# Four residual GroupNorm convolutions, three with generated depthwise taps, one binarized

A Trainium2 kernel in raw Bass, and a series of changes to it. Each change is traced through the code, then its result is given.

For each sample, `y` holds the whole image in SBUF and four layers add their convolutions to it, 24 duos of four group rows per layer, taken as 6 turns of 4 slots. The scalar engine writes normalized activations (or signs, in the dense layer) into `ring`; `pool` adds the fp16 remainder in depthwise layers, and DMAs from `sp` and `pool` copy neighbouring image rows into the two slots of `halo`. The tensor engine sums center, side and edge products of a duo in PSUM `acc`, even duos in `acc[:, 0]` and odd ones in `acc[:, 1]`. The vector engine adds the sums to `y`, collects statistics for the next layer and builds the weights, using banks of `acc[:, 0]` as scratch. Semaphores with running counts order the engines and the DMAs: `acc_full` and `acc_free` for PSUM, `high_ready` and `low_ready` for `ring`, `halo_copied` and `halo_wrapped` for `halo`; several of them start with a credit.

## The inputs

The reference program's inputs, by name, type and shape:

~~~text
x: float32 [8, 32, 384, 384]
L0_conv_w1: float32 [32, 128]
L0_conv_b1: float32 [128]
L0_conv_w2: float32 [128, 288]
L0_conv_b2: float32 [288]
L1_conv_W: float32 [32, 32, 3, 3]
L2_conv_w1: float32 [32, 128]
L2_conv_b1: float32 [128]
L2_conv_w2: float32 [128, 288]
L2_conv_b2: float32 [288]
L3_conv_w1: float32 [32, 128]
L3_conv_b1: float32 [128]
L3_conv_w2: float32 [128, 288]
L3_conv_b2: float32 [288]
~~~

## The kernel

This version passes the check below.

~~~python
from contextlib import ExitStack
import numpy as np
import concourse.bass as bass
from concourse import mybir
from concourse.alu_op_type import AluOpType as ALU
ACT = mybir.ActivationFunctionType
AX = mybir.AxisListType
F32 = mybir.dt.float32
F16 = mybir.dt.float16
B, C, H, W = 8, 32, 384, 384
HID = 128
TAPS = 9
S = 2
R = 4
CH = 16
P = S * CH * R
HV = C // CH
G = H // R
WS = W // S
DG = 4
BG = 2
BANKS = DG // BG
NB = BG * WS
DUOS = G // DG
SLOTS = 4
HALO_SLOTS = 2
TURNS = DUOS // SLOTS
RG = SLOTS * DG
WP = WS + 2
LAYERS = 4
DENSE = 1
DEPTHWISE = [0, 2, 3]
GN_EPS = 1e-5
X_SCALE = 64.0
W_SCALE = 1024.0
STORE_LAG = 4
LOAD_LAG = 5
AHEAD = TURNS
AHEAD_LAYER = 2
CHUNKS = AHEAD * BANKS * HV
AHEAD_LAG = 4
AHEAD_STAT_LAG = 1
STAT_LAG = 4
EDGE_COPIES = 6
WRAP_COPIES = 3
CENTER, SIDES, EDGES = range(3)
def shape_constants():
    p = np.arange(P)
    parity, ch, row = p // (CH * R), p // R % CH, p % R
    pair = ((ch[:, None] // 2) == (ch[None, :] // 2)).astype(np.float32) / (2 * R * S)
    same = (ch[:, None] == np.arange(CH)[None, :]).astype(np.float32)
    use = np.zeros((P, 3, S, R, 3, 3), np.float32)
    for q in p:
        for s_out in range(S):
            for r_out in range(R):
                def enter(kind, y, x):
                    dy, dx = y - r_out, x - s_out
                    if abs(dy) <= 1 and abs(dx) <= 1:
                        use[q, kind, s_out, r_out, dy + 1, dx + 1] = 1.0
                enter(CENTER, row[q], parity[q])
                if s_out != parity[q]:
                    enter(SIDES, row[q], -1 if parity[q] else S)
                y = -1 if row[q] % 2 == 0 else R
                if row[q] < 2:
                    enter(EDGES, y, parity[q])
                elif s_out != parity[q]:
                    enter(EDGES, y, -1 if parity[q] else S)
    return np.concatenate([pair, same, use.reshape(P, -1)], axis=1).astype(np.float32)
C_SAME = P
C_USE = C_SAME + CH
C_ALL = C_USE + 3 * S * R * TAPS
def halo_value(s, layer, j, k):
    per_turn = EDGE_COPIES * SLOTS // HALO_SLOTS
    upto = EDGE_COPIES * (k // HALO_SLOTS + 1)
    return (s * (LAYERS * TURNS * per_turn) + j * per_turn + (layer * TURNS * per_turn + upto + per_turn)) * 16
def wrap_value(s, layer, j):
    return (s * (LAYERS * TURNS) + j + (layer * TURNS + 1)) * (WRAP_COPIES * 16)
class Step:
    def __init__(self, j, k, i):
        self.j, self.k, self.i = j, k, i
    def lagged(self, lag):
        if self.i is not None and not 0 <= self.i - lag < DUOS:
            return None
        return self.j + (self.k - lag) // SLOTS, (self.k - lag) % SLOTS
def steps(eng, lag, peeled_end=0, drain=True):
    peeled = -(-lag // SLOTS)
    for i in range(peeled * SLOTS):
        yield Step(i // SLOTS, i % SLOTS, i)
    with eng.Fori(peeled, TURNS - peeled_end) as j:
        for k in range(SLOTS):
            yield Step(j, k, None)
    for i in range((TURNS - peeled_end) * SLOTS, DUOS + (lag if drain else 0)):
        yield Step(i // SLOTS, i % SLOTS, i)
def for_samples(eng, body):
    with eng.Fori(0, B - 1) as s:
        body(s, False)
    body(B - 1, True)
def conv_preact_kernel(nc, x, w1, b1, w2, b2, w_dense, consts, out):
    ctx = ExitStack()
    with ctx:
        def sb(name, shape, dt):
            return ctx.enter_context(nc.sbuf_tensor(name, shape, dt))
        def sem(name):
            return ctx.enter_context(nc.semaphore(name))
        y = sb("y", [P, HV, G, WS], F32)
        ring = sb("ring", [P, 2, HV, RG, WP], F16)
        halo = sb("halo", [P, HALO_SLOTS, 2, HV, DG, WP], F16)
        zero_row = sb("zero_row", [S * CH, 2, HV, WP], F16)
        xn = sb("xn", [P, HV, DG * WS], F32)
        w_split = sb("w_split", [P, HV, 2, 3, P], F16)
        w_signs = sb("w_signs", [P, HV, HV, 3, P], F16)
        cst = sb("cst", [P, C_ALL], F32)
        w1_sb = sb("w1_sb", [P, 3, HV, HID], F32)
        w2_sb = sb("w2_sb", [HID, 3, C * TAPS], F32)
        b1_sb = sb("b1_sb", [HID, 3], F32)
        b2_sb = sb("b2_sb", [P, 3, HV, TAPS], F32)
        stats = sb("stats", [P, HV, G // BG, 6], F32)
        ahead = sb("ahead", [P, NB], F32)
        ahead_stats = sb("ahead_stats", [P, HV, AHEAD * BANKS, 6], F32)
        agg = sb("agg", [P, HV, 2], F32)
        dev = sb("dev", [P, HV], F32)
        spread = sb("spread", [P, HV], F32)
        var = sb("var", [P, HV], F32)
        std = sb("std", [P, HV], F32)
        rstd = sb("rstd", [P, HV], F32)
        newton = sb("newton", [P, HV], F32)
        x_mul = sb("x_mul", [P, HV], F32)
        x_add = sb("x_add", [P, HV], F32)
        neg_mean = sb("neg_mean", [P, HV], F32)
        pooled = sb("pooled", [P, HV], F32)
        hidden = sb("hidden", [HID, P], F32)
        taps = sb("taps", [P, HV, TAPS], F32)
        tap_max = sb("tap_max", [P, HV], F32)
        tap_inv = sb("tap_inv", [P, HV], F32)
        out_mul = sb("out_mul", [P, HV], F32)
        parts = sb("parts", [P, HV, 2, TAPS], F16)
        by_place = sb("by_place", [P, HV, 2, 3 * S * R], F32)
        acc = ctx.enter_context(nc.psum_tensor("acc", [P, 2, HV, BANKS, 512], F32))
        dense_raw = [xn[:, 0, v * C * TAPS:(v + 1) * C * TAPS] for v in range(HV)]
        stage = xn[:, 1, 0:C * TAPS]
        ps_mean = acc[:, 0, 0, 0, 504:504 + HV]
        ps_var = acc[:, 0, 0, 1, 504:504 + HV]
        ps_hidden = acc[:, 0, 1, 0, 504:505]
        ps_taps = acc[:, 0, 1, 1, 0:C * TAPS]
        picked = acc[:, 0, 0, 0, 0:C * TAPS].rearrange("p (v c t) -> p v c t", v=HV, t=TAPS)
        masked = [acc[:, 0, h, 1 - h, 0:2 * 3 * S * R * TAPS].rearrange("p (a n t) -> p a n t", a=2, t=TAPS)
                  for h in range(HV)]
        pair_avg = cst[:, 0:P]
        same_ch = cst[:, C_SAME:C_USE]
        use = cst[:, C_USE:C_ALL].rearrange("p (k s n) -> p k s n", k=3, s=S)
        def replicas():
            for s in range(S):
                for r in range(R):
                    first = s * CH * R + r
                    yield slice(first, first + (CH - 1) * R + 1, R)
        params_in = sem("params_in")
        dense_in = [sem(f"dense_in{v}") for v in range(HV)]
        cleared = sem("cleared")
        setup_chain = sem("setup_chain")
        dense_ready = sem("dense_ready")
        duo_stats = sem("duo_stats")
        chain = sem("chain")
        loaded = [sem(f"loaded{k}") for k in range(SLOTS)]
        stored = [sem(f"stored{k}") for k in range(SLOTS)]
        ahead_in = sem("ahead_in")
        ahead_used = sem("ahead_used")
        agg_ready = sem("agg_ready")
        mean_ready = sem("mean_ready")
        spread_ready = sem("spread_ready")
        group_var_ready = sem("group_var_ready")
        var_ready = sem("var_ready")
        std_ready = sem("std_ready")
        affine_ready = sem("affine_ready")
        pooled_ready = sem("pooled_ready")
        hidden_sum_ready = sem("hidden_sum_ready")
        hidden_ready = sem("hidden_ready")
        taps_ready = sem("taps_ready")
        weights_ready = sem("weights_ready")
        xn_ready = sem("xn_ready")
        high_ready = [sem(f"high_ready{h}") for h in range(HV)]
        low_ready = [sem(f"low_ready{h}") for h in range(HV)]
        halo_copied = [sem(f"halo_copied{k}") for k in range(HALO_SLOTS)]
        acc_full = [[sem(f"acc_full{k}{h}") for h in range(HV)] for k in range(SLOTS)]
        halo_wrapped = {0: sem("halo_wrapped_above"), SLOTS - 1: sem("halo_wrapped_below")}
        wrap_below_seen = sem("wrap_below_seen")
        ring_released = [acc_full[k][HV - 1] for k in range(SLOTS)]
        acc_free = [[sem(f"acc_free{q}{h}") for h in range(HV)] for q in range(2)]
        wait_carrier = sem("wait_carrier")
        def settle(eng):
            eng.sem_inc(wait_carrier, 1)
        credited = [*(x for pair in acc_full + acc_free for x in pair), *low_ready, wrap_below_seen, ahead_used]
        def duo_count(s, layer, j, k):
            return s * (LAYERS * DUOS) + j * SLOTS + (layer * DUOS + k)
        def split_count(s, layer, j, k):
            return s * (len(DEPTHWISE) * DUOS) + j * SLOTS + (DEPTHWISE.index(layer) * DUOS + k + 1)
        def slot_uses(s, layer, j):
            return s * (LAYERS * TURNS) + j + (layer * TURNS + 1)
        def seen_count(s, layer, j):
            return s * (LAYERS * (TURNS - 1)) + j + (layer * (TURNS - 1) + 1)
        def acc_uses(s, layer, j, k):
            return s * (LAYERS * DUOS // 2) + j * (SLOTS // 2) + (layer * DUOS // 2 + k // 2 + 1)
        def chunks_before(s, j, k):
            return s * CHUNKS + j * SLOTS + k
        def duo_rows(j, k):
            return y[:, :, bass.ds(j * RG + k * DG, DG), :]
        def wait_halo_free(eng, s, layer, j, k):
            before = (k - HALO_SLOTS) % SLOTS
            eng.wait_ge(ring_released[before], slot_uses(s, layer, j) + (0 if k < HALO_SLOTS else 1))
            settle(eng)
        def copy_edge(eng, layer, k, below, g, ng, src):
            done = halo_wrapped[k] if (below, g, ng) in ((0, 0, 1), (1, DG - 1, 1)) else halo_copied[k % HALO_SLOTS]
            tile = halo[:, k % HALO_SLOTS].rearrange("p a v g w -> p (a v) (g w)")
            held = ring[:].rearrange("p a v g w -> p (a v) (g w)")
            zeros = zero_row[:].rearrange("p a v w -> p (a v) w")
            nv = HV if layer == DENSE else 2 * HV
            row = 0 if below else R - 1
            for part0, n, place, shift in ((0, S * CH, below, 0), (0, CH, 2 + below, -1), (CH, CH, 2 + below, 1)):
                size = ng * WP - abs(shift)
                at = slice(part0 * R + place, (part0 + n - 1) * R + place + 1, R)
                from_at = slice(part0 * R + row, (part0 + n - 1) * R + row + 1, R)
                d0, s0 = max(shift, 0), max(-shift, 0)
                dst = tile[at, 0:nv, g * WP + d0:g * WP + d0 + size]
                if src is None:
                    from_ = zeros[0:n, 0:nv, s0:s0 + size]
                else:
                    from_ = held[from_at, 0:nv, src * WP + s0:src * WP + s0 + size]
                eng.dma_start(dst, from_).then_inc(done, 16)
        block = ctx.enter_context(nc.Block())
        @block.sync
        def _(sp):
            def load(s, j, k):
                sp.dma_start(duo_rows(j, k), x[s, :, :, bass.ds(j * RG + k * DG, DG), :]).then_inc(loaded[k], 16)
            for i in range(SLOTS):
                load(0, 0, i)
            with sp.Fori(1, TURNS) as j:
                for k in range(SLOTS):
                    sp.wait_ge(loaded[k], j * 16)
                    load(0, j, k)
            def copy_halo(s, layer, j, k):
                wait_halo_free(sp, s, layer, j, k)
                for below in (0, 1):
                    g0, ng = (1, DG - 1) if not below and k == 0 else (0, DG - (below and k == SLOTS - 1))
                    copy_edge(sp, layer, k, below, g0, ng, k * DG + g0 + (1 if below else -1))
            def sample(s, last):
                for layer in range(LAYERS):
                    final = layer == LAYERS - 1
                    looks_ahead = layer == AHEAD_LAYER and not last
                    lag = AHEAD_LAG if looks_ahead else 1 if not final else STORE_LAG if last else LOAD_LAG
                    for step in steps(sp, lag):
                        made = step.lagged(0)
                        if made:
                            if layer == DENSE:
                                for h in range(HV):
                                    sp.wait_ge(high_ready[h], duo_count(s, layer, *made) + 1)
                                    settle(sp)
                            else:
                                for h in range(HV):
                                    sp.wait_ge(low_ready[h], split_count(s, layer, *made) + 1)
                                    settle(sp)
                        target = step.lagged(1)
                        if target:
                            copy_halo(s, layer, *target)
                        chunk = step.lagged(AHEAD_LAG) if looks_ahead else None
                        if chunk:
                            j, k = chunk
                            sp.wait_ge(ahead_used, chunks_before(s, j, k) + 1)
                            settle(sp)
                            first = (DUOS - AHEAD) * DG + j * DG + (k // HV) * BG
                            sp.dma_start(ahead[:], x[s + 1, :, k % HV, bass.ds(first, BG), :]
                                         .rearrange("p g w -> p (g w)")).then_inc(ahead_in, 16)
                        done = step.lagged(STORE_LAG) if final else None
                        if done:
                            j, k = done
                            for h in range(HV):
                                sp.wait_ge(acc_free[k % 2][h], acc_uses(s, layer, j, k) + 1)
                                settle(sp)
                            sp.dma_start(out[s, :, :, bass.ds(j * RG + k * DG, DG), :], duo_rows(j, k))\
                                .then_inc(stored[k], 16)
                        gone = step.lagged(LOAD_LAG) if final and not last else None
                        if gone:
                            j, k = gone
                            sp.wait_ge(stored[k], (s * TURNS + j + 1) * 16)
                            settle(sp)
                            sp.wait_ge(loaded[k], (s * TURNS + j + TURNS) * 16)
                            settle(sp)
                            load(s + 1, j, k)
            sp.wait_ge(cleared, 2)
            for_samples(sp, sample)
            for k in range(SLOTS):
                sp.wait_ge(stored[k], B * TURNS * 16)
        @block.gpsimd
        def _(pool):
            for start in credited:
                pool.sem_inc(start, 1)
            for start in halo_copied:
                pool.sem_inc(start, 16 * EDGE_COPIES * SLOTS // HALO_SLOTS)
            pool.memset(ring[:].rearrange("p a v g w -> p (a v g w)").bitcast(F32), 0.0).then_inc(cleared, 1)
            pool.memset(zero_row[:].rearrange("p a v w -> p (a v w)").bitcast(F32), 0.0).then_inc(cleared, 1)
            pool.wait_ge(cleared, 2)
            def sample(s, last):
                for layer in range(LAYERS):
                    for step in steps(pool, 1):
                        made = step.lagged(0)
                        if made and layer != DENSE:
                            j, k = made
                            for h in range(HV):
                                pool.wait_ge(high_ready[h], duo_count(s, layer, j, k) + 1)
                                spot = ring[:, :, h, k * DG:(k + 1) * DG, 1:WS + 1]
                                nc.gpsimd.tensor_tensor(spot[:, 1], xn[:, h].rearrange("p (g w) -> p g w", g=DG),
                                                        spot[:, 0], ALU.subtract).then_inc(low_ready[h], 1)
                        if made and made[1] == 1 and not (isinstance(made[0], int) and made[0] == 0):
                            pool.wait_ge(halo_wrapped[SLOTS - 1], wrap_value(s, layer, made[0] - 1))
                            settle(pool)
                            pool.sem_inc(wrap_below_seen, 1)
                        target = step.lagged(1)
                        if target and target[1] in halo_wrapped:
                            j, k = target
                            wait_halo_free(pool, s, layer, j, k)
                            if made:
                                for h in range(HV):
                                    if layer == DENSE:
                                        pool.wait_ge(high_ready[h], duo_count(s, layer, *made) + 1)
                                    else:
                                        pool.wait_ge(low_ready[h], split_count(s, layer, *made) + 1)
                                    settle(pool)
                            if k == 0:
                                copy_edge(pool, layer, k, 0, 0, 1, None if isinstance(j, int) and j == 0 else RG - 1)
                            else:
                                copy_edge(pool, layer, k, 1, DG - 1, 1,
                                          None if isinstance(j, int) and j == TURNS - 1 else 0)
            for_samples(pool, sample)
        @block.scalar
        def _(act):
            act.dma_start(cst[:], consts).then_inc(params_in, 16)
            for n in range(3):
                for at in replicas():
                    act.dma_start(w1_sb[at, n], w1[n].rearrange("(v c) m -> c v m", v=HV)).then_inc(params_in, 16)
                    act.dma_start(b2_sb[at, n], b2[n].rearrange("(v c t) -> c v t", v=HV, t=TAPS))\
                        .then_inc(params_in, 16)
                act.dma_start(w2_sb[:, n, :], w2[n]).then_inc(params_in, 16)
                act.dma_start(b1_sb[:, n:n + 1], b1[n].rearrange("(m a) -> m a", a=1)).then_inc(params_in, 16)
            for v in range(HV):
                for at in replicas():
                    act.dma_start(dense_raw[v][at, :], w_dense[v * CH:(v + 1) * CH, :]).then_inc(dense_in[v], 16)
            act.wait_ge(cleared, 2)
            act.wait_ge(dense_ready, 1)
            def sample(s, last):
                for layer in range(LAYERS):
                    if layer != DENSE:
                        act.wait_ge(var_ready, s * len(DEPTHWISE) + DEPTHWISE.index(layer) + 1)
                        nc.scalar.activation(std[:], var[:], ACT.Sqrt).then_inc(std_ready, 1)
                    act.wait_ge(affine_ready, s * LAYERS + layer + 1)
                    with act.Fori(0, TURNS) as j:
                        for k in range(SLOTS):
                            act.wait_ge(ring_released[k], slot_uses(s, layer, j))
                            k_next = (k + 1) % SLOTS
                            j_next = j if k == SLOTS - 1 else j - 1
                            act.wait_ge(halo_copied[k_next % HALO_SLOTS], halo_value(s, layer, j_next, k_next))
                            if k_next == 0:
                                act.wait_ge(halo_wrapped[k_next], wrap_value(s, layer, j))
                            elif k_next in halo_wrapped:
                                act.wait_ge(wrap_below_seen, seen_count(s, layer, j))
                            for h in range(HV):
                                if layer == 0 and h == 0:
                                    act.wait_ge(loaded[k], (s * TURNS + j + 1) * 16)
                                src = y[:, h, bass.ds(j * RG + k * DG, DG), :]
                                dst = ring[:, 0, h, k * DG:(k + 1) * DG, 1:WS + 1]
                                if layer == DENSE:
                                    nc.scalar.activation(dst, src, ACT.Sign, bias=neg_mean[:, h:h + 1])\
                                        .then_inc(high_ready[h], 1)
                                    continue
                                n = split_count(s, layer, j, k)
                                held = xn[:, h].rearrange("p (g w) -> p g w", g=DG)
                                act.wait_ge(low_ready[h], n)
                                nc.scalar.activation(held, src, ACT.Identity, bias=x_add[:, h:h + 1],
                                                     scale=x_mul[:, h:h + 1]).then_inc(xn_ready, 1)
                                act.wait_ge(xn_ready, (n - 1) * HV + h + 1)
                                nc.scalar.copy(dst, held).then_inc(high_ready[h], 1)
            for_samples(act, sample)
        @block.vector
        def _(dve):
            count = [0]
            def bank_stats(h, j, k):
                for bank in range(BANKS):
                    ins = nc.vector.bn_stats(
                        stats[:, h, bass.ds(j * (SLOTS * BANKS) + (k * BANKS + bank), 1), :]
                        .rearrange("p a b -> p (a b)"),
                        y[:, h, bass.ds(j * RG + (k * DG + bank * BG), BG), :].rearrange("p a b -> p (a b)"))
                return ins
            def row_stats(j, k):
                for h in range(HV):
                    ins = bank_stats(h, j, k)
                ins.then_inc(duo_stats, 1)
            def chunk_stats(s, j, k):
                dve.wait_ge(ahead_in, (chunks_before(s, j, k) + 1) * 16)
                nc.vector.bn_stats(ahead_stats[:, k % HV, bass.ds(j * BANKS + k // HV, 1), :].rearrange("p a b -> p (a b)"),
                                   ahead[:]).then_inc(ahead_used, 1)
            with dve.Fori(0, TURNS) as j:
                for k in range(SLOTS):
                    dve.wait_ge(loaded[k], (j + 1) * 16)
                    row_stats(j, k)
            def setup(ins):
                count[0] += 1
                ins.then_inc(setup_chain, 1)
                dve.wait_ge(setup_chain, count[0])
            dve.wait_ge(params_in, 16 * PARAM_DMAS)
            setup(nc.vector.tensor_scalar(w1_sb[:], w1_sb[:], 1.0 / (S * R), None, ALU.mult))
            signs = stage.rearrange("p (o t) -> p o t", t=TAPS)
            for v in range(HV):
                dve.wait_ge(dense_in[v], 16 * S * R)
                setup(nc.vector.tensor_scalar(stage, dense_raw[v], 0.0, None, ALU.is_lt))
                setup(nc.vector.scalar_tensor_tensor(stage, dense_raw[v], 0.0, stage, ALU.is_gt, ALU.subtract))
                for h in range(HV):
                    for kind in range(3):
                        for s_out in range(S):
                            for c0 in range(0, CH, CH // 2):
                                shape = [P, CH // 2, R, TAPS]
                                term = acc[:, 0, 0, (c0 > 0) * 1, 0:CH // 2 * R * TAPS]\
                                    .rearrange("p (c r t) -> p c r t", r=R, t=TAPS)
                                o = h * CH + c0
                                setup(nc.vector.tensor_tensor(
                                    term, signs[:, o:o + CH // 2, :].unsqueeze(2).to_broadcast(shape),
                                    use[:, kind, s_out, :].rearrange("p (r t) -> p r t", r=R).unsqueeze(1)
                                    .to_broadcast(shape), ALU.mult))
                                dst = w_signs[:, v, h, kind, :].rearrange("p (s c r) -> p s c r", s=S, r=R)
                                with nc.allow_low_precision(reason="one term of each sum is not zero"):
                                    nc.vector.tensor_reduce(dst[:, s_out, c0:c0 + CH // 2, :], term, AX.X, ALU.add)
            setup(nc.vector.memset(tap_max[:], 0.0))
            dve.sem_inc(dense_ready, 1)
            links = [0, 0]
            def link(ins, s=None):
                ins.then_inc(chain, 1)
                if s is None:
                    links[0] += 1
                    dve.wait_ge(chain, links[0])
                else:
                    links[1] += 1
                    dve.wait_ge(chain, s * CHAIN + (links[0] + links[1]))
            def aggregate(h):
                return nc.vector.bn_aggr(agg[:, h, :], stats[:, h].rearrange("p g s -> p (g s)"))
            def head(s, n_layer, n_split, w_at):
                dve.wait_ge(mean_ready, n_layer)
                link(nc.vector.tensor_tensor(dev[:], agg[:, :, 0], ps_mean, ALU.subtract), s)
                link(nc.vector.tensor_tensor(spread[:], dev[:], dev[:], ALU.mult), s)
                nc.vector.tensor_tensor(spread[:], spread[:], agg[:, :, 1], ALU.add).then_inc(spread_ready, 1)
                dve.wait_ge(group_var_ready, n_split)
                nc.vector.tensor_scalar(var[:], ps_var, GN_EPS, None, ALU.add).then_inc(var_ready, 1)
                dve.wait_ge(std_ready, n_split)
                link(nc.vector.reciprocal(rstd[:], std[:]), s)
                link(nc.vector.scalar_tensor_tensor(newton[:], rstd[:], -0.5, rstd[:], ALU.mult, ALU.mult), s)
                link(nc.vector.tensor_tensor(newton[:], newton[:], var[:], ALU.mult), s)
                link(nc.vector.scalar_tensor_tensor(rstd[:], newton[:], 1.5, rstd[:], ALU.add, ALU.mult), s)
                nc.vector.tensor_tensor(pooled[:], dev[:], rstd[:], ALU.mult).then_inc(pooled_ready, 1)
                link(nc.vector.tensor_scalar(x_mul[:], rstd[:], X_SCALE, None, ALU.mult), s)
                nc.vector.scalar_tensor_tensor(x_add[:], ps_mean, -1.0, x_mul[:], ALU.mult, ALU.mult)\
                    .then_inc(affine_ready, 1)
                dve.wait_ge(hidden_sum_ready, n_split)
                nc.vector.tensor_scalar(hidden[:], ps_hidden.to_broadcast([HID, P]),
                                        b1_sb[:, w_at:w_at + 1], 0.0, ALU.add, ALU.max).then_inc(hidden_ready, 1)
            dve.wait_ge(duo_stats, DUOS)
            for h in range(HV):
                last_agg = aggregate(h)
            last_agg.then_inc(agg_ready, 1)
            head(None, 1, 1, 0)
            def sample(s, last):
                links[1] = 0
                for layer in range(LAYERS):
                    n_layer = s * LAYERS + layer + 1
                    if layer == DENSE:
                        dve.wait_ge(mean_ready, n_layer)
                        nc.vector.tensor_scalar(neg_mean[:], ps_mean, -1.0, None, ALU.mult).then_inc(affine_ready, 1)
                    else:
                        n_split = s * len(DEPTHWISE) + DEPTHWISE.index(layer) + 1
                        w_at = DEPTHWISE.index(layer)
                        if layer > 0:
                            head(s, n_layer, n_split, w_at)
                        if layer == AHEAD_LAYER + 1 and not last:
                            chunk_stats(s, TURNS - 1, SLOTS - 2)
                        dve.wait_ge(taps_ready, n_split)
                        for h in range(HV):
                            pick = nc.vector.tensor_tensor(
                                picked[:, h], ps_taps.rearrange("p (v c t) -> p v c t", v=HV, t=TAPS)[:, h],
                                same_ch.unsqueeze(2).to_broadcast([P, CH, TAPS]), ALU.mult)
                        link(pick, s)
                        link(nc.vector.tensor_reduce(taps[:], picked.rearrange("p v c t -> p v t c"), AX.X, ALU.add), s)
                        link(nc.vector.tensor_tensor(taps[:], taps[:], b2_sb[:, w_at], ALU.add), s)
                        link(nc.vector.tensor_reduce(tap_max[:], taps[:], AX.X, ALU.max, apply_absolute_value=True), s)
                        link(nc.vector.tensor_scalar(tap_max[:], tap_max[:], 1.0 / W_SCALE, 1e-30, ALU.mult, ALU.max), s)
                        link(nc.vector.reciprocal(tap_inv[:], tap_max[:]), s)
                        for h in range(HV):
                            high = nc.vector.tensor_scalar(parts[:, h, 0], taps[:, h], tap_inv[:, h:h + 1], None,
                                                           ALU.mult)
                        link(high, s)
                        for h in range(HV):
                            low = nc.vector.scalar_tensor_tensor(parts[:, h, 1], taps[:, h], tap_inv[:, h:h + 1],
                                                                 parts[:, h, 0], ALU.mult, ALU.subtract)
                        link(low, s)
                        for h in range(HV):
                            shape = [P, 2, 3 * S * R, TAPS]
                            link(nc.vector.tensor_tensor(
                                masked[h], parts[:, h].unsqueeze(2).to_broadcast(shape),
                                use.rearrange("p k s (r t) -> p (k s r) t", t=TAPS).unsqueeze(1).to_broadcast(shape),
                                ALU.mult), s)
                            link(nc.vector.tensor_reduce(by_place[:, h], masked[h], AX.X, ALU.add), s)
                            shape = [P, 2 * 3 * S, CH, R]
                            nc.vector.tensor_tensor(
                                w_split[:, h].rearrange("p a k (s c r) -> p (a k s) c r", s=S, r=R),
                                by_place[:, h].rearrange("p a (n r) -> p (a n) r", r=R).unsqueeze(2).to_broadcast(shape),
                                same_ch.unsqueeze(1).unsqueeze(3).to_broadcast(shape), ALU.mult)\
                                .then_inc(weights_ready, 1)
                        link(nc.vector.tensor_scalar(out_mul[:], tap_max[:], 1.0 / X_SCALE, None, ALU.mult), s)
                        settle(dve)
                    final = layer == LAYERS - 1
                    looks_ahead = layer == AHEAD_LAYER and not last
                    if layer == AHEAD_LAYER + 1 and not last:
                        chunk_stats(s, TURNS - 1, SLOTS - 1)
                        dve.wait_ge(ahead_used, chunks_before(s, TURNS - 1, SLOTS - 1) + 2)
                        settle(dve)
                        nc.vector.tensor_copy(
                            stats[:, :, (DUOS - AHEAD) * BANKS:, :].rearrange("p v g s -> p v (g s)"),
                            ahead_stats[:].rearrange("p v g s -> p v (g s)")).then_inc(duo_stats, AHEAD)
                    loop = steps(dve, STAT_LAG, 1, False) if final and not last else \
                        steps(dve, 0) if final else \
                        steps(dve, AHEAD_STAT_LAG if looks_ahead else 0, 1, False)
                    for step in loop:
                        j, k = step.j, step.k
                        uses = acc_uses(s, layer, j, k)
                        def add(h):
                            dve.wait_ge(acc_full[k][h], slot_uses(s, layer, j) + 1)
                            dst = y[:, h, bass.ds(j * RG + k * DG, DG), :]\
                                .rearrange("p (b g) w -> p b (g w)", g=BG)
                            src = acc[:, k % 2, h, :, 0:NB]
                            if layer == DENSE:
                                ins = nc.vector.tensor_tensor(dst, src, dst, ALU.add)
                            else:
                                ins = nc.vector.scalar_tensor_tensor(dst, src, out_mul[:, h:h + 1], dst,
                                                                     ALU.mult, ALU.add)
                            ins.then_inc(acc_free[k % 2][h], 1)
                        if step.i == DUOS - 1 and not final:
                            for h in range(HV):
                                add(h)
                                dve.wait_ge(acc_free[k % 2][h], uses + 1)
                                ins = bank_stats(h, j, k)
                                if h == 0:
                                    link(ins, s)
                                    dve.wait_ge(duo_stats, n_layer * DUOS + (DUOS - 1))
                                else:
                                    ins.then_inc(duo_stats, 1)
                                    dve.wait_ge(duo_stats, n_layer * DUOS + DUOS)
                                settle(dve)
                                last_agg = aggregate(h)
                            last_agg.then_inc(agg_ready, 1)
                            continue
                        for h in range(HV):
                            add(h)
                        if not final:
                            for h in range(HV):
                                dve.wait_ge(acc_free[k % 2][h], uses + 1)
                            row_stats(j, k)
                        chunk = step.lagged(AHEAD_STAT_LAG) if looks_ahead else None
                        if chunk:
                            chunk_stats(s, *chunk)
                        if final and not last:
                            arrived = step.lagged(STAT_LAG)
                            if arrived and not (step.i and step.i - STAT_LAG >= DUOS - AHEAD):
                                dve.wait_ge(loaded[arrived[1]], (s * TURNS + arrived[0] + TURNS + 1) * 16)
                                row_stats(*arrived)
                            if step.i == DUOS - 3:
                                dve.wait_ge(duo_stats, n_layer * DUOS + DUOS)
                                settle(dve)
                                for h in range(HV):
                                    last_agg = aggregate(h)
                                last_agg.then_inc(agg_ready, 1)
                            if step.i == DUOS - 2:
                                head(s, n_layer + 1, n_split + 1, 0)
                assert last or links[1] == CHAIN, links
            for_samples(dve, sample)
        @block.tensor
        def _(pe):
            pe.wait_ge(params_in, 16 * PARAM_DMAS)
            pe.wait_ge(setup_chain, 1)
            pe.wait_ge(dense_ready, 1)
            def small(out_, lhsT, rhs, start=True, stop=True):
                return nc.tensor.matmul(out_, lhsT, rhs, start=start, stop=stop)
            def group_means(n_layer):
                pe.wait_ge(agg_ready, n_layer)
                small(ps_mean, pair_avg, agg[:, :, 0]).then_inc(mean_ready, 1)
            def group_variances(n_split):
                pe.wait_ge(spread_ready, n_split)
                small(ps_var, pair_avg, spread[:]).then_inc(group_var_ready, 1)
            def hidden_sums(n_split, w_at):
                pe.wait_ge(pooled_ready, n_split)
                for h in range(HV):
                    hid = small(ps_hidden, w1_sb[:, w_at, h, :], pooled[:, h:h + 1], h == 0, h == HV - 1)
                hid.then_inc(hidden_sum_ready, 1)
            group_means(1)
            group_variances(1)
            hidden_sums(1, 0)
            def sample(s, last):
                for layer in range(LAYERS):
                    n_layer = s * LAYERS + layer + 1
                    if layer > 0:
                        group_means(n_layer)
                    if layer != DENSE:
                        w_at = DEPTHWISE.index(layer)
                        n_split = s * len(DEPTHWISE) + w_at + 1
                        if layer > 0:
                            group_variances(n_split)
                            hidden_sums(n_split, w_at)
                        pe.wait_ge(hidden_ready, n_split)
                        small(ps_taps, hidden[:], w2_sb[:, w_at, :]).then_inc(taps_ready, 1)
                    else:
                        pe.wait_ge(affine_ready, n_layer)
                        settle(pe)
                    def terms(h, k):
                        now = slice(k * DG, (k + 1) * DG)
                        if layer == DENSE:
                            return [(w_signs[:, v, h], ring[:, 0, v, now], halo[:, k % HALO_SLOTS, 0, v])
                                    for v in range(HV)]
                        return [(w_split[:, h, a_w], ring[:, a_x, h, now], halo[:, k % HALO_SLOTS, a_x, h])
                                for a_w, a_x in ((0, 0), (0, 1), (1, 0))]
                    def full(h, k, w, tile, first=False, last=False):
                        for bank in range(BANKS):
                            src = tile[:, bank * BG:(bank + 1) * BG, 1:1 + WS]
                            mm = nc.tensor.matmul(acc[:, k % 2, h, bank, 0:NB], w, src, start=first, stop=last)
                        return mm
                    def sides(h, k, w, tile):
                        for turn in range(BANKS):
                            for left in (True, False):
                                bank = turn if left else 1 - turn
                                k0, m0, off = (64, 0, 0) if left else (0, 64, 2)
                                src = tile[k0:k0 + 64, bank * BG:(bank + 1) * BG, off:off + WS]
                                nc.tensor.matmul(acc[m0:m0 + 64, k % 2, h, bank, 0:NB],
                                                 w[k0:k0 + 64, m0:m0 + 64], src, start=False, stop=False)
                    def produced(h, j, k):
                        if layer == DENSE:
                            pe.wait_ge(high_ready[h], duo_count(s, layer, j, k) + 1)
                        else:
                            if isinstance(j, int) and j == 0 and k == 0:
                                pe.wait_ge(weights_ready, (n_split - 1) * HV + h + 1)
                            pe.wait_ge(low_ready[h], split_count(s, layer, j, k) + 1)
                    def centers(h, j, k):
                        pe.wait_ge(acc_free[k % 2][h], acc_uses(s, layer, j, k))
                        for n, (w, tile, _) in enumerate(terms(h, k)):
                            full(h, k, w[:, CENTER], tile, first=(n == 0))
                    def all_sides(h, k):
                        for w, tile, _ in terms(h, k):
                            sides(h, k, w[:, SIDES], tile)
                    def inside(j, k, small_between=None):
                        if layer == DENSE:
                            for h in range(HV):
                                produced(h, j, k)
                        for h in range(HV):
                            if layer != DENSE:
                                produced(h, j, k)
                            centers(h, j, k)
                            if isinstance(j, int) and j == 0 and k == 0:
                                all_sides(h, k)
                        if small_between:
                            small_between()
                        if not (isinstance(j, int) and j == 0 and k == 0):
                            for h in range(HV):
                                all_sides(h, k)
                    def halo_in(j, k):
                        pe.wait_ge(halo_copied[k % HALO_SLOTS], halo_value(s, layer, j, k))
                        if k in halo_wrapped:
                            pe.wait_ge(halo_wrapped[k], wrap_value(s, layer, j))
                    def half_edges(h, k):
                        of = terms(h, k)
                        for n, (w, _, tile) in enumerate(of):
                            mm = full(h, k, w[:, EDGES], tile, last=(n == len(of) - 1))
                        mm.then_inc(acc_full[k][h], 1)
                    def edges(j, k):
                        halo_in(j, k)
                        for h in range(HV):
                            half_edges(h, k)
                    inside(0, 0)
                    inside(0, 1)
                    edges(0, 0)
                    edges(0, 1)
                    for k in range(2, SLOTS):
                        inside(0, k)
                        edges(0, k)
                    with pe.Fori(1, TURNS - 1) as j:
                        for k in range(SLOTS):
                            inside(j, k)
                            edges(j, k)
                    j = TURNS - 1
                    for k in range(SLOTS - 1):
                        inside(j, k)
                        edges(j, k)
                    k = SLOTS - 1
                    if layer < LAYERS - 1:
                        for h in range(HV):
                            produced(h, j, k)
                        for h in range(HV):
                            centers(h, j, k)
                            all_sides(h, k)
                            if h == 0:
                                halo_in(j, k)
                            half_edges(h, k)
                    elif last:
                        inside(j, k)
                        edges(j, k)
                    else:
                        def means_between():
                            for h in range(HV):
                                pe.wait_ge(acc_free[0][h], acc_uses(s, layer, j, k) + 1)
                            settle(pe)
                            group_means(n_layer + 1)
                        inside(j, k, means_between)
                        group_variances(n_split + 1)
                        edges(j, k)
                        hidden_sums(n_split + 1, 0)
            for_samples(pe, sample)
PARAM_DMAS = 1 + 3 * (2 * S * R + 2)
CHAIN = 63
def kernel(**inputs):
    import concourse.bacc as bacc
    from concourse.bass_utils import run_bass_kernel_spmd
    def lay(a):
        return np.ascontiguousarray(a)
    xs = np.asarray(inputs["x"]).reshape(B, HV, CH, G, R, WS, S).transpose(0, 6, 2, 4, 1, 3, 5)
    arrays = {"x": lay(xs).reshape(B, P, HV, G, WS)}
    for n, name in enumerate(("L0", "L2", "L3")):
        for part in ("w1", "b1", "w2", "b2"):
            arrays[f"{part}_{n}"] = lay(inputs[f"{name}_conv_{part}"])
    arrays["w_dense"] = lay(np.asarray(inputs["L1_conv_W"]).reshape(C, C, TAPS).transpose(1, 0, 2)).reshape(C, C * TAPS)
    arrays["consts"] = shape_constants()
    nc = bacc.Bacc("TRN2", target_bir_lowering=False, num_devices=1)
    aps = {name: nc.dram_tensor(name, a.shape, mybir.dt.from_np(a.dtype), kind="ExternalInput").ap()
           for name, a in arrays.items()}
    out = nc.dram_tensor("out", (B, P, HV, G, WS), F32, kind="ExternalOutput").ap()
    conv_preact_kernel(nc, aps["x"], *([aps[f"{part}_{n}"] for n in range(3)] for part in ("w1", "b1", "w2", "b2")),
                       aps["w_dense"], aps["consts"], out)
    r = run_bass_kernel_spmd(nc, [arrays], core_ids=[0])
    got = r.results[0]["out"].reshape(B, S, CH, R, HV, G, WS).transpose(0, 4, 2, 5, 3, 6, 1)
    return lay(got).reshape(B, C, H, W)
~~~

## The check

Each version is built for the chip and then run in the instruction-level simulator with its race detector on. The run must end, and the outputs must be finite and agree with the reference within bounds. A version can fail by a data race (a PSUM bank conflict among them), a semaphore race, a deadlock, NaN or inf, wrong values, a read of memory that it has not written, or a refusal by the build. The simulator fills memory that was never written with NaN and refuses most reads of bytes that still belong to an earlier tile.

## Change 1, to the kernel above

~~~diff
--- before.py
+++ after.py
@@ -43,6 +43,9 @@
 STAT_LAG = 4
 EDGE_COPIES = 6
 WRAP_COPIES = 3
+IDLE_COLUMNS = 128
+IDLE_PRODUCTS_STATS = 35
+IDLE_PRODUCTS_WEIGHTS = 55
 CENTER, SIDES, EDGES = range(3)
 def shape_constants():
     p = np.arange(P)
@@ -582,6 +585,10 @@
             pe.wait_ge(dense_ready, 1)
             def small(out_, lhsT, rhs, start=True, stop=True):
                 return nc.tensor.matmul(out_, lhsT, rhs, start=start, stop=stop)
+            def keep_clock(products, q):
+                for _ in range(products):
+                    nc.tensor.matmul(acc[:, q, 0, 0, 0:IDLE_COLUMNS], w_signs[:, 0, 0, CENTER],
+                                     w_signs[:, 0, 0, EDGES, 0:IDLE_COLUMNS], start=True, stop=True)
             def group_means(n_layer):
                 pe.wait_ge(agg_ready, n_layer)
                 small(ps_mean, pair_avg, agg[:, :, 0]).then_inc(mean_ready, 1)
@@ -609,6 +616,8 @@
                             hidden_sums(n_split, w_at)
                         pe.wait_ge(hidden_ready, n_split)
                         small(ps_taps, hidden[:], w2_sb[:, w_at, :]).then_inc(taps_ready, 1)
+                        pe.wait_ge(acc_free[1][0], acc_uses(s, layer, 0, 1))
+                        keep_clock(IDLE_PRODUCTS_WEIGHTS, 1)
                     else:
                         pe.wait_ge(affine_ready, n_layer)
                         settle(pe)
~~~

The change defines `keep_clock` and, in each depthwise layer after the `ps_taps` product, makes the tensor engine wait on `acc_free[1][0]` and issue 55 products of `w_signs` into `acc[:, 1, 0, 0, 0:128]`. Two things are to be checked: whether the `acc_free[1][0]` wait orders these products after the last `add` that reads that bank, and whether `centers` for duo 1 replaces all they leave there.

`acc[:, 1, 0, 0]` is read by the vector engine only in `add(0)` of odd duos; `ps_mean` to `ps_taps`, `picked` and `masked` all lie in `acc[:, 0]`. Each such add increments `acc_free[1][0]`, which starts at 1. A layer has 12 odd duos, so after all earlier layers it stands at 48s + 12·layer + 1, exactly `acc_uses(s, layer, 0, 1)`. The wait therefore covers duo 23 of the layer before. At a sample boundary `head` sets `hidden_ready` ahead of duo 23's adds, but those need only `acc_full[3]`, signalled by products issued before `hidden_sums`, so the wait is met.

The Trainium skill, page "TensorE: Matmul & The Clock Gate", states that matmuls complete in program order. `centers(0, 0, 1)` therefore follows the filler, and its first `full` has `first=True` over columns 0:384, which replaces all 128 filler columns. The next vector read of the bank waits on `acc_full[1][0]`, raised by a still later product. The operand `w_signs` was complete at `dense_ready` and is never rewritten.

Verdict: it passes the check.

Result: the version passed the check.

## Change 2, on top of change 1

~~~diff
--- before.py
+++ after.py
@@ -45,7 +45,9 @@
 WRAP_COPIES = 3
 IDLE_COLUMNS = 128
 IDLE_PRODUCTS_STATS = 35
+IDLE_PRODUCTS_POOLED = 30
 IDLE_PRODUCTS_WEIGHTS = 55
+IDLE_PRODUCTS_SIGNS = 35
 CENTER, SIDES, EDGES = range(3)
 def shape_constants():
     p = np.arange(P)
@@ -302,6 +304,8 @@
             pool.wait_ge(cleared, 2)
             def sample(s, last):
                 for layer in range(LAYERS):
+                    wait_halo_free(pool, s, layer, 0, 0)
+                    copy_edge(pool, layer, 0, 0, 0, 1, None)
                     for step in steps(pool, 1):
                         made = step.lagged(0)
                         if made and layer != DENSE:
@@ -316,7 +320,7 @@
                             settle(pool)
                             pool.sem_inc(wrap_below_seen, 1)
                         target = step.lagged(1)
-                        if target and target[1] in halo_wrapped:
+                        if target and target[1] in halo_wrapped and step.i != 1:
                             j, k = target
                             wait_halo_free(pool, s, layer, j, k)
                             if made:
@@ -327,7 +331,7 @@
                                         pool.wait_ge(low_ready[h], split_count(s, layer, *made) + 1)
                                     settle(pool)
                             if k == 0:
-                                copy_edge(pool, layer, k, 0, 0, 1, None if isinstance(j, int) and j == 0 else RG - 1)
+                                copy_edge(pool, layer, k, 0, 0, 1, RG - 1)
                             else:
                                 copy_edge(pool, layer, k, 1, DG - 1, 1,
                                           None if isinstance(j, int) and j == TURNS - 1 else 0)
@@ -585,9 +589,9 @@
             pe.wait_ge(dense_ready, 1)
             def small(out_, lhsT, rhs, start=True, stop=True):
                 return nc.tensor.matmul(out_, lhsT, rhs, start=start, stop=stop)
-            def keep_clock(products, q):
+            def keep_clock(products, bank):
                 for _ in range(products):
-                    nc.tensor.matmul(acc[:, q, 0, 0, 0:IDLE_COLUMNS], w_signs[:, 0, 0, CENTER],
+                    nc.tensor.matmul(bank[:, 0:IDLE_COLUMNS], w_signs[:, 0, 0, CENTER],
                                      w_signs[:, 0, 0, EDGES, 0:IDLE_COLUMNS], start=True, stop=True)
             def group_means(n_layer):
                 pe.wait_ge(agg_ready, n_layer)
@@ -616,8 +620,6 @@
                             hidden_sums(n_split, w_at)
                         pe.wait_ge(hidden_ready, n_split)
                         small(ps_taps, hidden[:], w2_sb[:, w_at, :]).then_inc(taps_ready, 1)
-                        pe.wait_ge(acc_free[1][0], acc_uses(s, layer, 0, 1))
-                        keep_clock(IDLE_PRODUCTS_WEIGHTS, 1)
                     else:
                         pe.wait_ge(affine_ready, n_layer)
                         settle(pe)
@@ -708,6 +710,8 @@
                             if h == 0:
                                 halo_in(j, k)
                             half_edges(h, k)
+                        pe.wait_ge(acc_free[0][1], acc_uses(s, layer, j, k) + 1)
+                        keep_clock(IDLE_PRODUCTS_STATS, acc[:, 0, 1, 1])
                     elif last:
                         inside(j, k)
                         edges(j, k)
@@ -720,6 +724,7 @@
                         inside(j, k, means_between)
                         group_variances(n_split + 1)
                         edges(j, k)
+                        keep_clock(IDLE_PRODUCTS_POOLED, acc[:, 0, 1, 1])
                         hidden_sums(n_split + 1, 0)
             for_samples(pe, sample)
 PARAM_DMAS = 1 + 3 * (2 * S * R + 2)
~~~

The change issues each layer's zero copy above duo 0 before `pool`'s step loop instead of at step 1, and moves the filler products to layer ends, in `acc[:, 0, 1, 1]`. Two things are to be checked: whether every `halo_wrapped[0]` wait still counts the batch it needs without racing the earlier copy, and whether the vector engine is done with `acc[:, 0, 1, 1]` before each `keep_clock`.

`copy_edge` adds 3 × 16 = 48 to `halo_wrapped[0]`, and `wrap_value` expects 48 per turn. Target (0, 0) occurs only at `step.i == 1`, now skipped, so a layer issues one early batch and five from turns 1 to 5: six, as counted. The early batch waits for `acc_full[2][1]` to reach 24s + 6·layer + 1, which is duo 22 of the layer before. By then the tensor engine has passed `halo_in` for duos 20 and 22, so the older batch and the `sp` writes to that `halo` slot have landed and been read. Turn 1's batch waits for duo 2 of turn 0, behind duo 0's `halo_in`. Two batches on `halo_wrapped[0]` are never in flight together.

`acc[:, 0, 1, 1]` is read by `add(1)` of even duos and as `ps_taps`. In the first three layers `acc_uses(s, layer, j, k) + 1` equals 48s + 12·layer + 13: the credit plus every even `add(1)` through duo 22. In the final layer `means_between` has already waited for that count. Later, `ps_taps` or duo 0's `centers` overwrites the filler with `start=True`, in matmul order, before any vector read.

Verdict: it passes the check.

Result: the version passed the check.

## Change 3, to the kernel above

~~~diff
--- before.py
+++ after.py
@@ -324,7 +324,7 @@
                                         pool.wait_ge(low_ready[h], split_count(s, layer, *made) + 1)
                                     settle(pool)
                             if k == 0:
-                                copy_edge(pool, layer, k, 0, 0, 1, None if isinstance(j, int) and j == 0 else RG - 1)
+                                copy_edge(pool, layer, k, 0, 0, 1, RG - 1)
                             else:
                                 copy_edge(pool, layer, k, 1, DG - 1, 1,
                                           None if isinstance(j, int) and j == TURNS - 1 else 0)
~~~

The change makes `pool` copy the row above duo 0 from `ring` row `RG - 1` in every turn, where turn 0 formerly took it from `zero_row`. Two things are to be checked: whether the `halo` row above the image's first rows holds zeros in turn 0 of every layer and sample, and whether that read of `ring` is ordered against the writes of slot 3.

`ring` row `RG - 1` is row 15, the last row of slot 3. `pool` copies it for target (0, 0) at step 1, while turn 0 has not yet filled slot 3, so the copy carries what the slot held before the layer began. In layer 0 of sample 0 that is the `memset` zeros. In layer 1 it is duo 23 of layer 0: group row 95, and `from_at` with `R - 1` selects image row 383. `half_edges` for duo 0 multiplies this `halo` row like any other, so image row 383 acts as the row above row 0. The dense layer, whose operands are signs, there receives activations scaled by `X_SCALE`, 64. Every later layer and sample has the same stale row.

The read itself is ordered. The `high_ready` or `low_ready` wait for duo 1 of the new layer follows all writes of duo 23, and the scalar engine overwrites slot 3 only after `halo_wrapped[0]` reaches `wrap_value(s, layer, 0)`. Nothing races; the padding that should be zero is simply not zero, and the outputs at the top of the image are wrong.

Verdict: it gives wrong values.

Result: the version gave wrong values.

~~~text
output 0 (8, 32, 384, 384): relative error 1.676e+00 (under 2e-2 is asked for); farthest at (2, 31, 0, 319): -3096.4345703125 for 17.492469787597656
~~~

## Change 4, on top of change 2

~~~diff
--- before.py
+++ after.py
@@ -357,13 +357,15 @@
                         act.wait_ge(var_ready, s * len(DEPTHWISE) + DEPTHWISE.index(layer) + 1)
                         nc.scalar.activation(std[:], var[:], ACT.Sqrt).then_inc(std_ready, 1)
                     act.wait_ge(affine_ready, s * LAYERS + layer + 1)
-                    with act.Fori(0, TURNS) as j:
+                    def turn(j):
                         for k in range(SLOTS):
                             act.wait_ge(ring_released[k], slot_uses(s, layer, j))
                             k_next = (k + 1) % SLOTS
                             j_next = j if k == SLOTS - 1 else j - 1
-                            act.wait_ge(halo_copied[k_next % HALO_SLOTS], halo_value(s, layer, j_next, k_next))
-                            if k_next == 0:
+                            first = isinstance(j, int) and k_next == 0
+                            if not first:
+                                act.wait_ge(halo_copied[k_next % HALO_SLOTS], halo_value(s, layer, j_next, k_next))
+                            if k_next == 0 and not first:
                                 act.wait_ge(halo_wrapped[k_next], wrap_value(s, layer, j))
                             elif k_next in halo_wrapped:
                                 act.wait_ge(wrap_below_seen, seen_count(s, layer, j))
@@ -383,6 +385,9 @@
                                                      scale=x_mul[:, h:h + 1]).then_inc(xn_ready, 1)
                                 act.wait_ge(xn_ready, (n - 1) * HV + h + 1)
                                 nc.scalar.copy(dst, held).then_inc(high_ready[h], 1)
+                    turn(0)
+                    with act.Fori(1, TURNS) as j:
+                        turn(j)
             for_samples(act, sample)
         @block.vector
         def _(dve):
@@ -620,7 +625,10 @@
                             hidden_sums(n_split, w_at)
                         pe.wait_ge(hidden_ready, n_split)
                         small(ps_taps, hidden[:], w2_sb[:, w_at, :]).then_inc(taps_ready, 1)
+                        pe.wait_ge(acc_free[1][0], acc_uses(s, layer, 0, 1))
+                        keep_clock(IDLE_PRODUCTS_WEIGHTS, acc[:, 1, 0, 0])
                     else:
+                        keep_clock(IDLE_PRODUCTS_SIGNS, acc[:, 0, 1, 1])
                         pe.wait_ge(affine_ready, n_layer)
                         settle(pe)
                     def terms(h, k):
@@ -710,8 +718,6 @@
                             if h == 0:
                                 halo_in(j, k)
                             half_edges(h, k)
-                        pe.wait_ge(acc_free[0][1], acc_uses(s, layer, j, k) + 1)
-                        keep_clock(IDLE_PRODUCTS_STATS, acc[:, 0, 1, 1])
                     elif last:
                         inside(j, k)
                         edges(j, k)
@@ -724,7 +730,6 @@
                         inside(j, k, means_between)
                         group_variances(n_split + 1)
                         edges(j, k)
-                        keep_clock(IDLE_PRODUCTS_POOLED, acc[:, 0, 1, 1])
                         hidden_sums(n_split + 1, 0)
             for_samples(pe, sample)
 PARAM_DMAS = 1 + 3 * (2 * S * R + 2)
~~~

The change peels turn 0 from the scalar engine's loop, dropping its `halo_copied` and `halo_wrapped` waits before slot 3, and moves the filler products to before the weights and before the dense layer's `affine_ready` wait. Two things are to be checked: whether no copy for duo 0 of turn 0 reads `ring` slot 3, and whether `acc[:, 0, 1, 1]` and `acc[:, 1, 0, 0]` are free at their `keep_clock` calls.

Before turn 0, slot 3 holds duo 23 of the layer before. `copy_halo` reads it for duo 22 (row 12) and for duo 23. The scalar engine still waits on `ring_released[3]`, raised by duo 23's last product, and the tensor engine passed `halo_in` for duos 22 and 23 before that product, so those copies have landed. For duo 0 of turn 0, `sp` reads rows 0 to 4 and the early `copy_edge` reads `zero_row`; neither touches rows 12 to 15. The `elif` now taken asks for `seen_count(s, layer, 0)`, already met at `k = 2`.

In the dense layer `group_means(n_layer)` precedes `keep_clock` and waits on `agg_ready`, which the vector engine raises after all of layer 0's adds, so `acc[:, 0, 1, 1]` is free. `neg_mean` reads a different bank, `acc[:, 0, 0, 0]`. In depthwise layers `acc_free[1][0]` must reach 48s + 12·layer + 1, the credit plus every earlier `add(0)` of an odd duo, so `acc[:, 1, 0, 0]` is free too. `centers` later overwrites both with `start=True` over 384 columns, and the adds wait on `acc_full`.

Verdict: it passes the check.

Result: the version passed the check.
